# A change to a kernel

A Trainium2 kernel in Tile for eight cores. Each change is traced through the code before it is run; then its result is given, and at the end why.

## The inputs

From the reference program:

~~~python
kernel_name = 'mk_seq_postln_d1_jaxref_r8_d7400a'
~~~

The reference program's inputs, by name, type and shape, before any split over the cores:

~~~text
L0_attn_x: bfloat16 [4, 512, 128]
L0_attn_qkv_w: bfloat16 [384, 128]
L0_attn_qkv_b: bfloat16 [384]
L0_attn_fc_w: bfloat16 [128, 128]
L0_attn_fc_b: bfloat16 [128]
L0_ffn_w1_w: bfloat16 [512, 128]
L0_ffn_w1_s: bfloat16 [512]
L0_ffn_w2_w: bfloat16 [512, 128]
L0_ffn_w2_s: bfloat16 [512]
L0_ffn_h1_w: bfloat16 [512, 512]
L0_ffn_h1_s: bfloat16 [512]
L0_ffn_h2_w: bfloat16 [512, 512]
L0_ffn_h2_s: bfloat16 [512]
L0_ffn_w3_w: bfloat16 [128, 512]
L0_ffn_w3_s: bfloat16 [128]
~~~

## The kernel

This version passes the check below. Lines that stand in the diff are not repeated here, as marked.

~~~python
import contextlib
import math
import concourse.bass as bass
import concourse.tile as tile
from concourse import mybir
from concourse.libnrt import ArmIdentity
from concourse.kernels.custom_comms.operand import get_peer_info
AF = mybir.ActivationFunctionType
OP = mybir.AluOpType
AX = mybir.AxisListType
ENG = mybir.EngineType
F32 = mybir.dt.float32
BF = mybir.dt.bfloat16
SCALE = 8 ** -0.5
EPS = 1e-5
SHIFT = 70.0 / SCALE
ARMS = 128
GROW = 1.0234375
L_MIN = 1e-34
def input_shard_spec():
    batch = ("core_a", "core_b")
    spec = {"L0_attn_x": (batch, None, None)}
    for n in ("w1", "w2"):
        spec[f"L0_ffn_{n}_w"] = (batch, None)
        spec[f"L0_ffn_{n}_s"] = (batch,)
    for n in ("h1", "h2"):
        spec[f"L0_ffn_{n}_w"] = (batch, "hbm")
        spec[f"L0_ffn_{n}_s"] = (batch,)
    return spec
def _rank_addr(arm, r):
    want = arm.logical - arm.logical % 8 + r
    for k in range(ARMS):
        a = ArmIdentity(k, n=ARMS)
        if a.logical == want and a.pa.rid == arm.pa.rid:
            return a.pa
    raise ValueError(want)
def kernel(tc, ins, outs):
# ... lines 38 to 44 stand in the diff
        with contextlib.ExitStack() as spool:
            k.pss = spool.enter_context(tc.psum_pool(name="pss", bufs=2))
            with tc.manual_schedule(engines=order):
                k.start()
                k.front()
            with tc.manual_schedule(engines={ENG.Activation}):
                k.attend()
                spool.close()
                k.clear()
                with tc.collective(replica_groups=[list(range(8))], shared_outs=[k.every[:]], sems=1) as cc, \
                        tc.psum_pool(name="pst", bufs=4, reuse_waits="tile") as k.pst:
                    k.cc = cc
                    k.tail()
        o2 = out[:, :, :].rearrange("b (r p t) e -> p (b r) t e", r=2, p=128)
        nc.sync.dma_start(out=o2[:, 0], in_=k.mine[:])
        nc.sync.dma_start(out=o2[:, 1:8], in_=k.every[:, 1:8])
class _Kernel:
    def __init__(self, tc, nc, ins, cst, wrk, ps, pp):
        self.tc, self.nc, self.ins, self.cst, self.wrk, self.ps, self.pp = tc, nc, ins, cst, wrk, ps, pp
    def c(self, shape, name, dt=BF):
        return self.cst.tile(shape, dt, name=name)
    def ld(self, eng, shape, name, src):
        t = self.c(shape, name)
        eng.dma_start(out=t[:], in_=src)
        return t
    def start(self):
        nc, ins, g, v = self.nc, self.ins, self.nc.gpsimd, self.nc.vector
        self.hb = nc.tensor.partition_id() % 2
        x = ins["L0_attn_x"]
        self.xk = self.ld(nc.sync, [128, 2, 2, 128], "xk", x[0, :, :].rearrange("(h p t) d -> p h t d", h=2, p=128))
        self.wn = self.ld(nc.scalar, [96, 4, 128], "wn", ins["L0_attn_qkv_w"][:, :].rearrange("(c p) d -> p c d", p=96))
        nc.scalar.preload_act_table_set("natural_log_exp_and_others")
        col = lambda n: ins[n].rearrange("(p o) -> p o", p=128)
        self.brow0 = self.ld(nc.sync, [1, 384], "brow0", ins["L0_attn_qkv_b"].rearrange("(o e) -> o e", o=1))
        self.raw = self.c([128, 768], "raw")
        self.sraw = self.c([128, 4], "sraw")
        o = 0
        for i, n in enumerate(("w1", "w2", "h1", "h2")):
            w = ins[f"L0_ffn_{n}_w"]
            nc.sync.dma_start(out=self.raw[:, o:o + w.shape[1]], in_=w[:, :])
            o += w.shape[1]
        for i, n in enumerate(("w1", "w2", "h1", "h2")):
            nc.sync.dma_start(out=self.sraw[:, i:i + 1], in_=col(f"L0_ffn_{n}_s"))
        self.s3 = self.ld(nc.sync, [128, 1], "s3", col("L0_ffn_w3_s"))
        self.n3 = self.ld(nc.sync, [128, 512], "n3", ins["L0_ffn_w3_w"][:, :])
        self.vb = self.c([128, 1], "vb")
        nc.sync.dma_start(out=self.vb[:], in_=ins["L0_attn_qkv_b"].rearrange("(h s j) -> h j s", s=3, j=8)[:, :, 2])
        self.fcw = self.ld(nc.sync, [128, 128], "fcw", ins["L0_attn_fc_w"][:, :])
        self.fcb = self.ld(nc.sync, [128, 1], "fcb", col("L0_attn_fc_b"))
        self.zz = self.c([128, 512], "zz")
        v.memset(self.zz[:], 0.0)
        self.wTp = self.c([128, 2, 8, 32], "wTp")
        v.memset(self.wTp[:], 0.0)
        self.bpad = self.c([1, 8, 32], "bpad")
        v.memset(self.bpad[:], 0.0)
        v.memset(self.bpad[:, :, 16:18], -SHIFT)
        self.one1 = self.c([1, 128], "one1")
# ... lines 102 to 107 stand in the diff
        g.memset(hm[:], 1.0)
        spr = self.c([128, 4, 2], "spr", F32)
        g.memset(spr[:], 0.0)
        self.selN = self.c([128, 4, 32], "selN")
        g.memset(self.selN[:], 0.0)
        g.affine_select(out=ident[:], in_=ident[:], compare_op=OP.not_equal, fill=1.0, base=0,
                        pattern=[[-1, 128]], channel_multiplier=1)
        g.affine_select(out=hm[:], in_=hm[:], compare_op=OP.is_ge, fill=0.0, base=0,
                        pattern=[[-32, 4], [-8, 2]], channel_multiplier=1)
        g.affine_select(out=hm[:], in_=hm[:], compare_op=OP.is_ge, fill=0.0, base=7,
                        pattern=[[32, 4], [8, 2]], channel_multiplier=-1)
        g.affine_select(out=spr[:], in_=spr[:], compare_op=OP.not_equal, fill=1.0, base=-16,
                        pattern=[[-32, 4], [-1, 2]], channel_multiplier=1)
        g.tensor_scalar(self.selN[:, :, 16:18], hm[:], GROW, None, op0=OP.mult)
        self.tiny = self.c([128, 1], "tiny", F32)
        g.memset(self.tiny[:], 1e-30)
        self.eps = self.c([128, 1], "eps", F32)
# ... lines 125 to 130 stand in the diff
        self.nhalf = self.c([128, 1], "nhalf", F32)
# ... lines 132 to 137 stand in the diff
        g.tensor_copy(self.mk[:], hs[:].unsqueeze(2).to_broadcast([128, 8, 128]))
        self.kneg = self.c([128, 1], "kneg", F32)
        v.tensor_reduce(out=self.kneg[:], in_=spr[:].rearrange("p g j -> p (g j)"), axis=AX.X, op=OP.add, negate=True)
    def dummy(self, k, n=256):
        for _ in range(k):
            self.nc.tensor.matmul(self.dm[:, 0:n], lhsT=self.zz[:, 0:128], rhs=self.zz[:, 0:n], start=True, stop=True)
# ... lines 144 to 158 stand in the diff
        for i in range(4):
            pe.transpose(wp[i // 2][:, 96 * (i % 2):96 * (i % 2) + 96], self.wn[:, i, :], ident[0:96, 0:96])
        qp0 = ps.tile([128, 258], F32, name="qp0", tag="o")
        for i in range(2):
            pe.matmul(qp0[:, 256 + i:257 + i], lhsT=self.bpad[:, 4 * i:4 * i + 4].rearrange("o g r -> o (g r)"),
                      rhs=self.one1[:, 0:1], start=True, stop=True)
        wpv = [w[:].rearrange("d (h a s j) -> d s h a j", a=2, s=3, j=8) for w in wp]
        wto = lambda q, i: wTp[:, q, 4 * i:4 * i + 4, 0:16].rearrange("d h (a j) -> d h a j", a=2)
        v.tensor_copy(wto(1, 0), wpv[0][:, 1])
        a.copy(wto(0, 0), wpv[0][:, 0])
        v.tensor_copy(wto(1, 1), wpv[1][:, 1])
        v.tensor_copy(wto(0, 1), wpv[1][:, 0])
        bcol = self.bcol = self.c([128, 2], "bcol", F32)
        v.tensor_copy(bcol[:], qp0[:, 256:258])
        wTv = self.c([128, 128], "wTv")
        for i in range(2):
            a.copy(wTv[:, 64 * i:64 * i + 64].rearrange("d (h j) -> d h j", j=8),
                   wp[i][:].rearrange("d (h s j) -> d s h j", s=3, j=8)[:, 2])
        kT = self.kT = [self.c([128, 512], f"kT{i}") for i in range(2)]
# ... lines 178 to 184 stand in the diff
        def qfin(i, t, src, ct):
            xq = wrk.tile([128, 128], BF, name=f"xq{i}{t}", tag="xq")
            if i == 0:
                v.scalar_tensor_tensor(out=xq[:], in0=src, scalar=bcol[:, 0:1], in1=ct, op0=OP.add, op1=OP.add)
            else:
                v.tensor_tensor(xq[:], src, ct, op=OP.add)
            for hq in range(2):
                v.tensor_tensor(qm[i][t][:, hq], xq[:].unsqueeze(1).to_broadcast([128, 4, 128]),
                                self.mk[:, 4 * hq:4 * hq + 4], op=OP.mult)
        qsq = [self.c([128, 256], f"qsq{i}") for i in range(2)]
        ksq = [self.c([128, 512], f"ksq{i}") for i in range(2)]
        k2 = [self.c([128, 1], f"k2{i}", F32) for i in range(2)]
        kp = self.pss.tile([128, 2, 512], F32, name="kp", tag="s")
        projk(0, kp[:, 0])
        projq(0, qp0[:, 0:256])
        vp = self.pss.tile([128, 2, 512], F32, name="vp", tag="s")
        projk(1, vp[:, 1])
        kn = ps.tile([128, 512], F32, name="kn0", tag="m")
        for w in (slice(0, 256), slice(256, 512)):
            a.activation(ksq[0][:, w], kp[:, 0, w], AF.Square)
            pe.matmul(kn[:, w], lhsT=selN, rhs=ksq[0][:, w], start=True, stop=True)
        a.activation(qsq[0][:], qp0[:, 0:256], AF.Square, bias=bcol[:, 0:1])
        a.activation(kT[0][:], kp[:, 0], AF.Identity, bias=self.kneg[:])
        qn0 = ps.tile([128, 256], F32, name="qn0", tag="m")
        pe.matmul(qn0[:], lhsT=selN, rhs=qsq[0][:], start=True, stop=True)
        v.tensor_reduce(out=k2[0][:], in_=kn[:], axis=AX.X, op=OP.max)
        v.tensor_scalar(kT[1][:], vp[:, 1], self.kneg[:], None, op0=OP.add)
        qp1 = ps.tile([128, 256], F32, name="qp1", tag="m")
        projq(1, qp1[:])
        self.dummy(2)
        for kt in range(4):
            pe.matmul(vp[:, 0, kt * 128:(kt + 1) * 128], lhsT=xT[:, kt * 128:(kt + 1) * 128], rhs=wTv[:], start=True, stop=True)
        lq = [self.c([128, 128], f"lq{t}", F32) for t in range(2)]
        ct = [self.c([128, 128], f"ct{t}") for t in range(2)]
        for t in range(2):
            a.activation(lq[t][:], qn0[:, 128 * t:128 * t + 128], AF.Ln, bias=self.tiny[:], scale=k2[0][:])
            a.activation(ct[t][:], lq[t][:], AF.Exp, scale=0.5)
        a.copy(vaug[:, :, :, 0:8], vp[:, 0].rearrange("p (k h j) -> p k h j", k=4, j=8))
        a.activation(ksq[1][:], kT[1][:], AF.Square)
        self.consts2()
        self.dummy(2)
        self.wprep()
        qfin(0, 0, qp0[:, 0:128], ct[0][:])
        self.S(0)
        self.S(1)
        self.oinit(0)
        self.wevac()
        qs1 = self.c([128, 256], "qs1", F32)
        v.tensor_scalar(qs1[:], qp1[:], bcol[:, 1:2], None, op0=OP.add)
        v.tensor_tensor(qsq[1][:], qs1[:], qs1[:], op=OP.mult)
        kn1 = ps.tile([128, 512], F32, name="kn1", tag="m")
        pe.matmul(kn1[:], lhsT=selN, rhs=ksq[1][:], start=True, stop=True)
        qn1 = ps.tile([128, 256], F32, name="qn1", tag="m")
        pe.matmul(qn1[:], lhsT=selN, rhs=qsq[1][:], start=True, stop=True)
        v.tensor_reduce(out=k2[1][:], in_=kn1[:], axis=AX.X, op=OP.max)
        qk1 = self.c([128, 256], "qk1", F32)
        v.tensor_scalar(qk1[:], qn1[:], k2[1][:], 1e-30, op0=OP.mult, op1=OP.add)
        qfin(0, 1, qp0[:, 128:256], ct[1][:])
        self.share()
        self.attend = lambda: self._attend(locals_)
        locals_ = dict(qfin=qfin, qk1=qk1, qs1=qs1)
    def _attend(self, d):
# ... lines 247 to 304 stand in the diff
    def clear(self):
        e = self.every[:].rearrange("p r t d -> p (r t d)")
        self.nc.gpsimd.tensor_scalar(e[:, 0:512], self.allw[:, 7, 0:512], 0.0, None, op0=OP.mult)
        for w in range(1, 4):
# ... lines 309 to 323 stand in the diff
        engines = [ENG.PE, ENG.Activation, ENG.DVE, ENG.Pool]
        self.good = self.nc.values_load(self.cnt[0:1, 0:1], engines=engines, min_val=0, max_val=256)
    def redo(self):
# ... lines 327 to 346 stand in the diff
    def lnx(self, t, y, nm):
        nc, wrk = self.nc, self.wrk
        j2 = wrk.tile([128, 129], BF, name=f"xj{nm}{t}", tag="j2")
        self.rx = wrk.tile([128, 1], F32, name=f"rx{nm}{t}", tag="rs")
        nc.scalar.activation(j2[:], y[:], AF.Square, scale=128 ** -0.5, accum_out=self.rx[:])
        nc.scalar.activation(self.rx[:], self.rx[:], AF.Ln)
        nc.scalar.activation(self.rx[:], self.rx[:], AF.Exp, scale=-0.5)
    def exact(self, t):
        nc, wrk, pe, v = self.nc, self.wrk, self.nc.tensor, self.nc.vector
        o = self.o[t] = self.ps.tile([128, 512], F32, name=f"xo{t}", tag="o")
        ov = o[:, 0:144].rearrange("p (h j) -> p h j", j=9)
# ... lines 358 to 364 stand in the diff
            v.tensor_tensor(qh[:], qs[:].unsqueeze(1).to_broadcast([128, 8, 128]),
                            self.hm[:].rearrange("p g j -> p (g j)").unsqueeze(2).to_broadcast([128, 8, 128]), op=OP.mult)
            for i in range(0, 8, 2):
                nm = wrk.tile([128, 2], F32, name=f"xm{t}{st}{i}", tag="xm")
                p = wrk.tile([128, 2, 512], BF, name=f"xp{t}{st}{i}", tag="xp")
                tp = self.pst.tile([128, 2, 4, 128], BF, name=f"xt{t}{st}{i}", tag="t")
                pT = wrk.tile([128, 2, 4, 128], BF, name=f"xpT{t}{st}{i}", tag="xpT")
                for j in range(2):
                    s = self.pst.tile([128, 512], F32, name=f"xs{t}{st}{i}{j}", tag="t")
                    pe.matmul(s[:], lhsT=qh[:, i + j], rhs=self.kT[st][:], start=True, stop=True)
                    v.tensor_reduce(out=nm[:, j:j + 1], in_=s[:], axis=AX.X, op=OP.max, negate=True)
                    nc.scalar.activation(p[:, j], s[:], AF.Exp, bias=nm[:, j:j + 1])
                    for k in range(4):
                        pe.transpose(tp[:, j, k], p[:, j, 128 * k:128 * k + 128], self.ident[:])
                v.tensor_copy(pT[:], tp[:])
                for j in range(2):
                    h = 8 * st + i + j
                    for k in range(4):
                        pe.matmul(ov[:, h], lhsT=pT[:, j, k], rhs=self.vaug[:, k, h], start=(k == 0 and h == 0),
                                  stop=(k == 3), skip_group_check=True)
    def consts2(self):
        g, s = self.nc.gpsimd, self
        s.cen = s.c([128, 128], "cen")
        g.tensor_scalar(s.cen[:], s.ident[:], 1.0 / 128, None, op0=OP.subtract)
        s.cen2 = s.c([128, 128], "cen2")
        g.tensor_scalar(s.cen2[:], s.cen[:], 2.0, None, op0=OP.mult)
        s.wt = {}
        f = s.c([128, 4], "sf", F32)
        g.tensor_copy(f[:], s.sraw[:])
        s.ws = s.c([128, 768], "ws")
        for i, (lo, hi) in enumerate(((0, 128), (128, 256), (256, 512), (512, 768))):
            g.tensor_scalar(s.ws[:, lo:hi], s.raw[:, lo:hi], f[:, i:i + 1], 0.5 if i == 1 else 1.0, op0=OP.mult, op1=OP.mult)
        f3 = s.c([128, 1], "sf3", F32)
        g.tensor_copy(f3[:], s.s3[:])
        s.w3s = s.c([128, 512], "ws3")
        g.tensor_scalar(s.w3s[:], s.n3[:], f3[:], None, op0=OP.mult)
    def wprep(self):
        nc = self.nc
        p = self.ps.tile([128, 5, 128], BF, name="pw", tag="m")
        nc.tensor.transpose(p[:, 0], self.ws[:, bass.ds(self.hb * 128, 128)], self.ident[:])
        for i in range(4):
            nc.tensor.transpose(p[:, 1 + i], self.ws[:, 256 + 128 * i:384 + 128 * i], self.ident[:])
        self.myw = self.c([128, 640], "myw")
        self.pw = p
    def wevac(self):
        self.nc.vector.tensor_copy(self.myw[:], self.pw[:].rearrange("p i f -> p (i f)"))
    def share(self):
        tc = self.tc
        self.allw = self.c([128, 8, 640], "allw")
        with tc.collective(replica_groups=[list(range(8))], shared_outs=[self.allw[:]], sems=1) as cc:
            cc.remote_dma_broadcast_einops(self.allw[:], self.myw[:], remote_sem=cc.sems[0], repeat="R p f -> S p R f")
            cc.wait_inc(cc.sems[0], 16, acquire=[self.allw[:]])
    def w12(self, i, c):
        return self.allw[:, 2 * c + i, 0:128]
# ... lines 419 to 460 stand in the diff
        fp = ps.tile([128, 128], F32, name="fp", tag="m")
        nc.tensor.matmul(fp[:], lhsT=self.fcw[:], rhs=self.cen[:], start=True, stop=True)
        fcT = self.wt["fc"] = self.c([128, 128], "fcT")
        nc.vector.tensor_copy(fcT[:], fp[:])
    def bprep(self):
        nc, ps = self.nc, self.ps
        bp = ps.tile([1, 128], F32, name="bp", tag="m")
        nc.tensor.matmul(bp[:], lhsT=self.vb[:], rhs=self.wt["fc"][:], start=True, stop=False)
        nc.tensor.matmul(bp[:], lhsT=self.fcb[:], rhs=self.cen[:], start=False, stop=True)
        self.brow = self.c([1, 128], "brow")
        nc.vector.tensor_copy(self.brow[:], bp[:])
    def w3prep(self):
        nc = self.nc
        p = self.ps.tile([128, 4, 128], F32, name="p3", tag="m")
        w3 = self.w3s
        for k in range(4):
            nc.tensor.matmul(p[:, k], lhsT=w3[:, 128 * k:128 * k + 128], rhs=self.cen[:], start=True, stop=True)
# ... lines 478 to 495 stand in the diff
        tp = ps.tile([128, 128], BF, name=f"tp{t}", tag="m")
        nc.tensor.transpose(tp[:], self.on[t][:].rearrange("p h j -> p (h j)"), self.ident[:])
        self.oT[t] = wrk.tile([128, 128], BF, name=f"oT{t}", tag="oT")
        nc.vector.tensor_copy(self.oT[t][:], tp[:])
    def fc(self, t):
        self.nc.tensor.matmul(self.y[t][:, 0:128], lhsT=self.oT[t][:], rhs=self.wt["fc"][:], start=False, stop=True)
    def rstd(self, t, y, nm):
        nc, wrk = self.nc, self.wrk
        j2 = wrk.tile([128, 129], BF, name=f"j{nm}{t}", tag="j2")
        ss = wrk.tile([128, 1], F32, name=f"ss{nm}{t}", tag="ss")
# ... lines 506 to 556 stand in the diff
                    self.nc.tensor.matmul(ps[hf][:, c], lhsT=self.wh(name, k, 2 * hf + c),
                                          rhs=src[k // 2][:, k % 2], start=(k == 0 and c == 0),
# ... lines 559 to 582 stand in the diff
            r = arm.logical % 8
            if r != 0:
                pi = get_peer_info(arm.pa, _rank_addr(arm, 0))
                cc.remote_dma(every[:, r], mine[:], remote_sem=cc.sems[0], pid=pi.peer_pid,
                              routing_id=pi.peer_routing_id, dma_engine_mask=pi.peer_dma_mask)
            else:
                tot = sum(bin(get_peer_info(_rank_addr(arm, k), arm.pa).peer_dma_mask).count("1") for k in range(1, 8))
                cc.wait_entry_barrier(synchronizes=[every[:]])
                cc.wait_inc(cc.sems[0], tot, acquire=[every[:]])
~~~

## The check

Each version is built for the chip and then run in the instruction-level simulator with its race detector on. The run must end, and the outputs must be finite and agree with the reference within bounds. A version can fail by a data race, a semaphore race, a deadlock, NaN or inf, wrong values, a read of memory that it has not written, or a refusal by the build. The simulator fills memory that was never written with NaN and refuses most reads of bytes that still belong to an earlier tile. Tile gives a tile its slot at its first write; tiles of one tag take their slots in the order in which the code first writes them, while other ready work may be reordered; a deadlock over slots is found when the kernel is built. The race detector takes semaphore waits and drains, with what follows from them, as order. Queue order serves between TensorE's matmuls and transposes, except in the row-tile case below; on another engine it does not order a compute instruction's write after an earlier compute instruction's read, whatever the distance. It also counts as data races, when nothing orders them, two engines on one PSUM bank and 32-partition quadrant, reads included; two matmuls from different row tiles of one tiling mode into one bank and quadrant; and two Pool instructions in which different Q7 cores both read or both write the same 16 partitions, the cores being counted from each operand's start partition. A wait on an engine's compute instruction covers its earlier compute instructions. Most reads of SBUF or PSUM bytes last written under another tensor's name are refused, padding included.

## Change 1, to the kernel above

~~~diff
--- before.py
+++ after.py
@@ -38,7 +38,7 @@
     nc = tc.nc
     out = outs[0]
     with tc.sbuf_pool(name="cst", bufs=1) as cst, tc.sbuf_pool(name="wrk", bufs=2) as wrk, \
-            tc.sbuf_pool(name="pp", bufs=3) as pp, \
+            tc.sbuf_pool(name="pp", bufs=1) as pp, \
             tc.psum_pool(name="ps", bufs=2) as ps:
         order = {ENG.PE, ENG.Activation, ENG.DVE, ENG.Pool, ENG.SP}
         k = _Kernel(tc, nc, ins, cst, wrk, ps, pp)
@@ -102,6 +102,9 @@
         v.memset(self.one1[:], 1.0)
         self.every = self.c([128, 8, 2, 128], "every")
         self.mine = self.c([128, 2, 128], "mine")
+        self.x1T = self.c([128, 256], "x1T")
+        self.r2 = [self.c([128, 2, 256], f"r2{i}") for i in range(2)]
+        self.pt3 = [self.c([128, 1088], f"p{i}") for i in range(3)]
         self.ident = ident = self.c([128, 128], "ident")
         g.memset(ident[:], 0.0)
         hm = self.hm = self.c([128, 4, 2], "hm", F32)
@@ -125,6 +128,10 @@
         g.memset(self.eps[:], EPS)
         self.onesc = self.c([128, 1], "onesc")
         g.memset(self.onesc[:], 1.0)
+        self.lm = self.c([128, 3], "lm", F32)
+        self.onesh = self.c([128, 1], "onesh")
+        g.memset(self.onesh[:], 1.0)
+        g.memset(self.onesh[64:128], 0.0)
         self.lrow = self.c([1, 16, 9], "lrow")
         g.memset(self.lrow[:], 0.0)
         g.memset(self.lrow[:, :, 8:9], 1e-37)
@@ -132,6 +139,8 @@
         g.memset(self.nhalf[:], -0.5)
         self.vaug = self.c([128, 4, 16, 9], "vaug")
         g.memset(self.vaug[:, :, :, 8:9], 1.0)
+        for p in self.pt3:
+            g.memset(p[:, 1024:1088], 0.0)
         hs = self.c([128, 8], "hs")
         g.tensor_tensor(hs[:], hm[:].rearrange("p g j -> p (g j)"), spr[:].rearrange("p g j -> p (g j)"), op=OP.add)
         self.mk = self.c([128, 8, 128], "mk")
@@ -144,15 +153,17 @@
     def front(self):
         nc, ps, wrk, v, a, pe = self.nc, self.ps, self.wrk, self.nc.vector, self.nc.scalar, self.nc.tensor
         ident, wTp, vaug = self.ident, self.wTp, self.vaug
-        self.sp, self.pt, self.o, self.x1T, self.ab, self.on, self.y, self.oT = {}, {}, {}, {}, {}, {}, {}, {}
+        self.dmk = None
+        self.sp, self.pt, self.o, self.ab, self.on, self.y, self.oT, self.x1 = {}, {}, {}, {}, {}, {}, {}, {}
         self.dm = ps.tile([128, 512], F32, name="dm", tag="o")
         pe.matmul(self.dm[:, 0:256], lhsT=self.zz[:, 0:128], rhs=self.zz[:, bass.ds(self.hb * 256, 256)], start=True, stop=True)
         self.dummy(3)
         xp = ps.tile([128, 512], BF, name="xp", tag="m")
         for i in range(4):
             pe.transpose(xp[:, i * 128:(i + 1) * 128], self.xk[:, i // 2, i % 2, :], ident[:])
-        self.xT = xT = self.c([128, 512], "xT")
-        v.tensor_copy(xT[:], xp[:])
+        self.xT = xT = self.c([128, 576], "xT")
+        v.memset(xT[:, 512:576], 0.0)
+        v.tensor_copy(xT[:, 0:512], xp[:])
         a.copy(self.bpad[:, :, 0:16].rearrange("o h (a j) -> o h a j", a=2),
                self.brow0[:].rearrange("o (h a s j) -> o s h a j", a=2, s=3, j=8)[:, 0])
         wp = [ps.tile([128, 192], BF, name="wp0", tag="m"), self.pss.tile([128, 192], BF, name="wp1", tag="s")]
@@ -178,7 +189,7 @@
         qm = self.qm = [[self.c([128, 2, 4, 128], f"qm{i}{t}") for t in range(2)] for i in range(2)]
         selN = self.selN[:].rearrange("p g r -> p (g r)")
         def projk(i, dst):
-            pe.matmul(dst, lhsT=wTp[:, 1, 4 * i:4 * i + 4].rearrange("d g r -> d (g r)"), rhs=xT[:], start=True, stop=True)
+            pe.matmul(dst, lhsT=wTp[:, 1, 4 * i:4 * i + 4].rearrange("d g r -> d (g r)"), rhs=xT[:, 0:512], start=True, stop=True)
         def projq(i, dst):
             pe.matmul(dst, lhsT=wTp[:, 0, 4 * i:4 * i + 4].rearrange("d g r -> d (g r)"),
                       rhs=xT[:, bass.ds(self.hb * 256, 256)], start=True, stop=True)
@@ -247,58 +258,57 @@
         ps, v, a, pe = self.ps, self.nc.vector, self.nc.scalar, self.nc.tensor
         qfin, qk1, qs1 = (d[n] for n in "qfin qk1 qs1".split())
         ct1 = self.c([128, 256], "ct1")
-        def guard_s1_ln():
+        def guard_s1():
             a.activation(qk1[:], qk1[:], AF.Ln)
-        def guard_s1_act():
             a.activation(ct1[:], qk1[:], AF.Exp, scale=0.5)
         def qfin1(t):
             return lambda: qfin(1, t, qs1[:, 128 * t:128 * t + 128], ct1[:, 128 * t:128 * t + 128])
-        acts = {2: guard_s1_ln, 3: guard_s1_act}
+        acts = {2: guard_s1}
         fill = {
-            1: [self.fcprep], 2: [self.w3prep], 3: [self.bprep], 4: [qfin1(0)], 5: [qfin1(1)], 7: [lambda: self.ypre(0)],
-            11: [lambda: self.norm(0)], 12: [lambda: self.fc(0), lambda: self.ln1(0)], 14: [lambda: self.ypre(1)],
+            2: [qfin1(0)], 3: [self.fcprep], 4: [qfin1(1)], 5: [self.bprep], 6: [self.w3prep],
+            8: [lambda: self.ypre(0)], 9: [lambda: self.norm(0), lambda: self.low(0)],
+            10: [lambda: self.onT(0)], 11: [lambda: self.fc(0), lambda: self.ln1(0), lambda: self.ypre(1), lambda: self.norm(1), lambda: self.low(1)],
+            12: [lambda: self.onT(1), lambda: self.x1t(0)], 13: [lambda: self.fc(1), lambda: self.ln1(1), lambda: self.ypre(2)],
+            14: [lambda: self.x1t(1), lambda: self.keep(2)],
         }
-        mid = {14: lambda: self.onT(0)}
         with self.tc.manual_schedule(engines={ENG.PE, ENG.Activation}):
             for n in range(16):
                 self.EX(n)
                 if n in acts:
                     acts[n]()
-                if n == 11:
-                    self.AV(n)
                 if n + 2 < 16:
-                    self.S(n + 2, mid.get(n + 2))
-                if n != 11:
-                    self.AV(n)
+                    self.S(n + 2)
+                self.AV(n)
                 for f in fill.get(n, []):
                     f()
     def tail(self):
         a = self.nc.scalar
         a.preload_act_table_set("gelu_and_others")
-        self.norm(1)
-        self.x1t(0)
-        self.onT(1)
-        self.fc(1)
-        self.keep(self.pt[15], 2)
+        self.norm(2)
+        self.onT(2)
+        self.fc(2)
+        self.low(2)
         self.l12(0)
         self.flag()
-        g0 = self.glu(0)
-        self.ln1(1)
+        def late():
+            with self.tc.high_priority():
+                self.ln1(2)
+                self.x1t(2)
+        g0 = self.glu(0, late)
         p0 = self.hl(0, "h1", g0)
-        self.x1t(1)
         self.l12(1)
+        g1 = self.glu(1)
         r0 = self.gelu(0, "h1", p0)
-        g1 = self.glu(1)
+        p1 = self.hl(1, "h1", g1)
         p0 = self.hl(0, "h2", r0)
-        r0 = self.gelu(0, "h2", p0)
-        p1 = self.hl(1, "h1", g1)
-        f0 = self.fin(0, r0)
         r1 = self.gelu(1, "h1", p1)
+        self.gelu(0, "h2", p0)
+        p1 = self.hl(1, "h2", r1)
+        f0 = self.fin(0)
+        self.gelu(1, "h2", p1)
         self.ln2(0, f0)
-        p1 = self.hl(1, "h2", r1)
-        r1 = self.gelu(1, "h2", p1)
         self.count()
-        f1 = self.fin(1, r1)
+        f1 = self.fin(1)
         self.ln2(1, f1)
         self.redo()
         self.send()
@@ -309,15 +319,11 @@
             self.nc.gpsimd.tensor_copy(e[:, 512 * w:512 * w + 512], e[:, 0:512])
     def flag(self):
         nc, wrk, ps = self.nc, self.wrk, self.ps
-        lm = wrk.tile([128, 2], F32, name="lm", tag="lm")
-        for t in range(2):
-            ov = self.o[t][:, 0:144].rearrange("p (h j) -> p h j", j=9)
-            nc.vector.tensor_reduce(out=lm[:, t:t + 1], in_=ov[:, :, 8], axis=AX.X, op=OP.min)
-        ok = wrk.tile([128, 2], BF, name="ok", tag="ok")
-        nc.vector.tensor_scalar(ok[:], lm[:], L_MIN, None, op0=OP.is_ge)
         cp = ps.tile([1, 1], F32, name="cp", tag="m")
-        for t in range(2):
-            nc.tensor.matmul(cp[:], lhsT=self.onesc[:], rhs=ok[:, t:t + 1], start=(t == 0), stop=(t == 1))
+        ok = wrk.tile([128, 3], BF, name="ok", tag="ok")
+        nc.vector.tensor_scalar(ok[:], self.lm[:], L_MIN, None, op0=OP.is_ge)
+        for t in range(3):
+            nc.tensor.matmul(cp[:], lhsT=(self.onesh if t else self.onesc)[:], rhs=ok[:, t:t + 1], start=(t == 0), stop=(t == 2))
         self.cnt = wrk.tile([1, 1], mybir.dt.int32, name="cnt", tag="cnt")
         nc.vector.tensor_copy(self.cnt[:], cp[:])
     def count(self):
@@ -327,20 +333,22 @@
         tc, nc, wrk = self.tc, self.nc, self.wrk
         mine2 = self.c([128, 2, 128], "mine2")
         with tc.If(self.good < 256):
-            for t in range(2):
+            for t in range(3):
                 self.exact(t)
                 self.norm(t)
                 self.ypre(t)
                 self.onT(t)
                 self.fc(t)
                 self.lnx(t, self.y[t], "a")
-                self.x1 = wrk.tile([128, 128], BF, name=f"xx1{t}", tag="x1")
-                nc.vector.tensor_scalar(self.x1[:], self.y[t][:, 0:128], self.rx[:], None, op0=OP.mult)
+                self.diag(t, self.rx)
+                nc.vector.tensor_copy(self.x1[t][:], self.y[t][:, 0:128])
                 self.x1t(t)
+            for t in range(2):
                 self.l12(t)
                 r = self.gelu(t, "h1", self.hl(t, "h1", self.glu(t)))
-                r = self.gelu(t, "h2", self.hl(t, "h2", r))
-                f = self.fin(t, r)
+                self.gelu(t, "h2", self.hl(t, "h2", r))
+            for t in range(2):
+                f = self.fin(t)
                 self.lnx(t, f, "b")
                 nc.vector.tensor_scalar(mine2[:, t], f[:, 0:128], self.rx[:], None, op0=OP.mult)
             nc.gpsimd.tensor_copy(self.mine[:], mine2[:])
@@ -358,7 +366,7 @@
         for st in range(2):
             qp = self.ps.tile([128, 128], F32, name=f"xqp{t}{st}", tag="m")
             pe.matmul(qp[:], lhsT=self.wTp[:, 0, 4 * st:4 * st + 4].rearrange("d g r -> d (g r)"),
-                      rhs=self.xT[:, bass.ds(self.hb * 256 + t * 128, 128)], start=True, stop=True)
+                      rhs=self.xT[:, bass.ds(self.hb * 256 + self.off[t], 128)], start=True, stop=True)
             qs = wrk.tile([128, 128], BF, name=f"xqs{t}{st}", tag="xqs")
             v.tensor_scalar(qs[:], qp[:], self.bcol[:, st:st + 1], SCALE, op0=OP.add, op1=OP.mult)
             qh = wrk.tile([128, 8, 128], BF, name=f"xqh{t}{st}", tag="xqh")
@@ -419,42 +427,50 @@
     def wh(self, name, k, c):
         o = (128 if name == "h1" else 384) + 128 * (k % 2)
         return self.allw[:, 2 * c + k // 2, o:o + 128]
-    chunks = [(t, st, hq, kp) for st in range(2) for t in range(2) for hq in range(2) for kp in range(2)]
-    def S(self, n, mid=None):
+    off = (0, 128, 192)
+    col = (slice(0, 128), slice(128, 192), slice(192, 256))
+    batch = (slice(0, 192), slice(192, 256))
+    chunks = [(0, 0, h, k) for h in (0, 1) for k in (0, 1)] + [(1, 0, 0, 0), (1, 0, 0, 1)] + \
+        [(0, 1, h, k) for h in (0, 1) for k in (0, 1)] + [(t, st, 0, k) for t, st in ((1, 1), (2, 0), (2, 1)) for k in (0, 1)]
+    def S(self, n):
         t, st, hq, kp = self.chunks[n]
-        sp = self.sp[n] = self.pss.tile([128, 2, 4, 128], F32, name=f"s{n}", tag="s")
+        sp = self.sp[n] = self.pss.tile([128, 1024], F32, name=f"s{n}", tag="s")
+        qm = self.qm[st]
         for kk in range(2):
             k0 = (2 * kp + kk) * 128
-            if kk == 1 and mid:
-                mid()
-            self.nc.tensor.matmul(sp[:, kk], lhsT=self.kT[st][:, k0:k0 + 128], rhs=self.qm[st][t][:, hq], start=True, stop=True)
+            dst = sp[:, 512 * kk:512 * kk + 512]
+            if t == 0:
+                rhs = qm[0][:, hq]
+                dst = dst.rearrange("p (h q) -> p h q", h=4)
+            else:
+                o = self.off[t] - 128
+                rhs = qm[1][:].rearrange("p a g q -> p (a g) q")[:, :, o:o + 64]
+                dst = dst.rearrange("p (h q) -> p h q", h=8)
+            self.nc.tensor.matmul(dst, lhsT=self.kT[st][:, k0:k0 + 128], rhs=rhs, start=True, stop=True)
     def EX(self, n):
-        self.pt[n] = self.pp.tile([128, 2, 4, 128], BF, name=f"p{n}", tag="p")
-        self.nc.scalar.activation(self.pt[n][:], self.sp[n][:], AF.Exp, scale=SCALE)
+        self.pt[n] = self.pt3[n % 3]
+        self.nc.scalar.activation(self.pt[n][:, 0:1024], self.sp[n][:], AF.Exp, scale=SCALE)
     def oinit(self, t):
         self.o[t] = self.ps.tile([128, 512], F32, name=f"o{t}", tag="o")
         self.nc.tensor.matmul(self.o[t][:, 0:144], lhsT=self.one1[:, 0:128], rhs=self.lrow[:].rearrange("o h j -> o (h j)"),
                               start=True, stop=False, skip_group_check=True)
-    def keep(self, src, k):
-        dm = self.ps.tile([128, 512], F32, name="dmk", tag="o")
-        w = src[:]
-        if len(w.shape) == 4:
-            w = w[:, 0].rearrange("p h q -> p (h q)")
-        else:
-            w = w.rearrange("p c q -> p (c q)")
-        n = w.shape[1]
+    def keep(self, k):
+        if self.dmk is None:
+            self.dmk = self.ps.tile([128, 512], F32, name="dmk", tag="o")
         for _ in range(k):
-            self.nc.tensor.matmul(dm[:, 0:n], lhsT=self.zz[:, 0:128], rhs=w, start=True, stop=True)
+            self.nc.tensor.matmul(self.dmk[:], lhsT=self.zz[:, 0:128], rhs=self.zz[:], start=True, stop=True)
     def AV(self, n):
         t, st, hq, kp = self.chunks[n]
         if t not in self.o:
             self.oinit(t)
         ov = self.o[t][:, 0:144].rearrange("p (h j) -> p h j", j=9)
+        nh, w = (4, 128) if t == 0 else (8, 64)
         for kk in range(2):
-            for hh in range(4):
+            for hh in range(nh):
                 h = 8 * st + 4 * hq + hh
                 kt = 2 * kp + kk
-                self.nc.tensor.matmul(ov[:, h], lhsT=self.pt[n][:, kk, hh], rhs=self.vaug[:, kt, h],
+                q0 = 512 * kk + w * hh
+                self.nc.tensor.matmul(ov[:, h], lhsT=self.pt[n][:, q0:q0 + 128], rhs=self.vaug[:, kt, h],
                                       start=False, stop=(kt == 3), skip_group_check=True)
     def fcprep(self):
         nc, ps = self.nc, self.ps
@@ -478,18 +494,21 @@
         w = self.wt["3"] = self.c([128, 4, 128], "T3")
         nc.vector.tensor_copy(w[:], p[:])
     def norm(self, t):
-        nc, wrk, ps = self.nc, self.wrk, self.ps
+        nc, wrk = self.nc, self.wrk
         ov = self.o[t][:, 0:144].rearrange("p (h j) -> p h j", j=9)
+        self.on[t] = wrk.tile([128, 16, 8], BF, name=f"on{t}", tag="on")
         rc = wrk.tile([128, 16, 1], F32, name=f"rc{t}", tag="rc")
         nc.vector.reciprocal(rc[:], ov[:, :, 8:9])
-        on = wrk.tile([128, 16, 8], BF, name=f"on{t}", tag="on")
-        nc.vector.tensor_tensor(on[:], ov[:, :, 0:8], rc[:].to_broadcast([128, 16, 8]), op=OP.mult)
-        self.on[t] = on
+        nc.vector.tensor_tensor(self.on[t][:], ov[:, :, 0:8], rc[:].to_broadcast([128, 16, 8]), op=OP.mult)
+    def low(self, t):
+        ov = self.o[t][:, 0:144].rearrange("p (h j) -> p h j", j=9)
+        self.nc.vector.tensor_reduce(out=self.lm[:, t:t + 1], in_=ov[:, :, 8], axis=AX.X, op=OP.min)
     def ypre(self, t):
         nc, ps = self.nc, self.ps
         y = self.y[t] = ps.tile([128, 129], F32, name=f"y{t}", tag="m")
         nc.vector.memset(y[:, 128:129], (128 * EPS) ** 0.5)
-        nc.tensor.matmul(y[:, 0:128], lhsT=self.xT[:, bass.ds(self.hb * 256 + t * 128, 128)], rhs=self.cen2[:], start=True, stop=False)
+        nc.tensor.matmul(y[:, 0:128], lhsT=self.xT[:, bass.ds(self.hb * 256 + self.off[t], 128)], rhs=self.cen2[:],
+                         start=True, stop=False)
         nc.tensor.matmul(y[:, 0:128], lhsT=self.one1[:, 0:128], rhs=self.brow[:], start=False, stop=False)
     def onT(self, t):
         nc, wrk, ps = self.nc, self.wrk, self.ps
@@ -506,51 +525,70 @@
         nc.scalar.activation(j2[:], y[:], AF.Square, scale=128 ** -0.5, accum_out=ss[:])
         rs = wrk.tile([128, 1], F32, name=f"rs{nm}{t}", tag="rs")
         nc.gpsimd.tensor_tensor(rs[:], ss[:], self.nhalf[:], op=OP.pow)
-        return rs
+        ys = wrk.tile([128, 128], BF, name=f"ys{nm}{t}", tag="ys")
+        nc.scalar.copy(ys[:], y[:, 0:128])
+        return rs, ys
+    def diag(self, t, rs):
+        self.x1[t] = self.wrk.tile([128, 128], BF, name=f"ys{t}", tag="ys")
+        self.dg = self.wrk.tile([128, 128], BF, name=f"dg{t}", tag="dg")
+        self.nc.vector.tensor_scalar(self.dg[:], self.ident[:], rs[:], None, op0=OP.mult)
     def ln1(self, t):
         nc, wrk = self.nc, self.wrk
-        if t == 0:
-            st = wrk.tile([128, 6], F32, name="st", tag="st")
+        if t < 2:
+            st = wrk.tile([128, 6], F32, name=f"st{t}", tag="st")
             nc.vector.bn_stats(st[:], self.y[t][:, 0:128])
-            mv = wrk.tile([128, 2], F32, name="mv", tag="mv")
+            mv = wrk.tile([128, 2], F32, name=f"mv{t}", tag="mv")
             nc.vector.bn_aggr(mv[:], st[:])
             nc.vector.tensor_scalar(mv[:, 1:2], mv[:, 1:2], EPS, None, op0=OP.add)
-            rs = wrk.tile([128, 1], F32, name="rs0", tag="rs")
+            rs = wrk.tile([128, 1], F32, name=f"rs{t}", tag="rs")
             nc.gpsimd.tensor_tensor(rs[:], mv[:, 1:2], self.nhalf[:], op=OP.pow)
+            ys = wrk.tile([128, 128], BF, name=f"ys{t}", tag="ys")
+            nc.vector.tensor_copy(ys[:], self.y[t][:, 0:128])
         else:
-            rs = self.rstd(t, self.y[t], "a")
-        self.x1 = wrk.tile([128, 128], BF, name=f"x1{t}", tag="x1")
-        nc.vector.tensor_scalar(self.x1[:], self.y[t][:, 0:128], rs[:], None, op0=OP.mult)
+            rs, ys = self.rstd(t, self.y[t], "a")
+        self.diag(t, rs)
+        self.x1[t] = ys
     def x1t(self, t):
-        nc, wrk, ps = self.nc, self.wrk, self.ps
-        tp = ps.tile([128, 128], BF, name=f"xtp{t}", tag="m")
-        nc.tensor.transpose(tp[:], self.x1[:], self.ident[:])
-        self.x1T[t] = wrk.tile([128, 128], BF, name=f"x1T{t}", tag="x1T")
-        nc.vector.tensor_copy(self.x1T[t][:], tp[:])
+        nc, ps, w = self.nc, self.ps, 64 if t else 128
+        tp = ps.tile([128, 128], F32, name=f"xtp{t}", tag="m")
+        nc.tensor.matmul(tp[:, 0:w], lhsT=self.x1[t][:], rhs=self.dg[:, 0:w], start=True, stop=True)
+        nc.vector.tensor_copy(self.x1T[:, self.col[t]], tp[:, 0:w])
     def l12(self, t):
-        a = [self.pst.tile([128, 2, 128], F32, name=f"a{t}{hf}", tag="t") for hf in range(2)]
-        b = [(self.ps if t else self.pst).tile([128, 4, 128], F32, name=f"b{t}", tag="m" if t else "t")]
-        b = [b[0][:, 0:2], b[0][:, 2:4]]
+        w = self.batch[t].stop - self.batch[t].start
+        a = [self.pst.tile([128, 2, w], F32, name=f"a{t}{hf}", tag="t") for hf in range(2)]
+        if t == 0:
+            b = [self.pst.tile([128, 2, w], F32, name=f"b{t}{hf}", tag="t") for hf in range(2)]
+            b = [x[:] for x in b]
+        else:
+            b = self.ps.tile([128, 4, w], F32, name=f"b{t}", tag="m")
+            b = [b[:, 0:2], b[:, 2:4]]
         for i, dst, hf in ((0, a[0], 0), (0, a[1], 1), (1, b[0], 0), (1, b[1], 1)):
             for c in range(2):
-                self.nc.tensor.matmul(dst[:, c], lhsT=self.w12(i, 2 * hf + c), rhs=self.x1T[t][:], start=True, stop=True)
-        self.ab[t] = a, b
-    def glu(self, t):
+                self.nc.tensor.matmul(dst[:, c], lhsT=self.w12(i, 2 * hf + c), rhs=self.x1T[:, self.batch[t]], start=True, stop=True)
+        self.ab[t] = a, b, w
+    def glu(self, t, hook=None):
         nc, wrk = self.nc, self.wrk
-        a, b = self.ab[t]
-        new = lambda n, hf, dt: wrk.tile([128, 2, 128], dt, name=f"{n}{t}{hf}", tag=f"{n}{hf}")
+        a, b, w = self.ab[t]
+        new = lambda n, hf, dt: wrk.tile([128, 2, w], dt, name=f"{n}{t}{hf}", tag=f"{n}{hf}{t}")
         th = [new("th", hf, F32) for hf in range(2)]
         u, bs, gt = ([new(n, hf, BF) for hf in range(2)] for n in ("u", "bs", "g"))
-        for hf in range(2):
+        def tanh(hf):
             nc.scalar.activation(th[hf][:], a[hf][:], AF.Tanh, scale=0.5)
-        for hf in range(2):
+        def side(hf):
             nc.scalar.copy(bs[hf][:], b[hf])
+        def prod1(hf):
             nc.vector.scalar_tensor_tensor(out=u[hf][:], in0=th[hf][:], scalar=1.0, in1=a[hf][:], op0=OP.add, op1=OP.mult)
-        for hf in range(2):
+        def prod2(hf):
             nc.vector.tensor_tensor(gt[hf][:], u[hf][:], bs[hf][:], op=OP.mult)
+        tanh(0), tanh(1), side(0)
+        if hook:
+            hook()
+        side(1)
+        prod1(0), prod1(1), prod2(0), prod2(1)
         return gt
     def hl(self, t, name, src):
-        ps = [self.pst.tile([128, 2, 128], F32, name=f"h{name}{t}{hf}", tag="t") for hf in range(2)]
+        w = self.batch[t].stop - self.batch[t].start
+        ps = [self.pst.tile([128, 2, w], F32, name=f"h{name}{t}{hf}", tag="t") for hf in range(2)]
         for ks, hf in (((0, 1), 0), ((0, 1), 1), ((2, 3), 0), ((2, 3), 1)):
             for k in ks:
                 for c in range(2):
@@ -559,24 +597,30 @@
                                           stop=(k == 3), skip_group_check=True)
         return ps
     def gelu(self, t, name, p):
+        w = self.batch[t].stop - self.batch[t].start
         rs = []
         for hf in range(2):
-            r = self.wrk.tile([128, 2, 128], BF, name=f"r{name}{t}{hf}", tag=f"r{name}{hf}")
-            self.nc.scalar.activation(r[:], p[hf][:], AF.Gelu)
-            rs.append(r)
+            if name == "h1":
+                r = self.wrk.tile([128, 2, w], BF, name=f"r{name}{t}{hf}", tag=f"r{name}{hf}{t}")
+                rs.append(r)
+                dst = r[:]
+            else:
+                dst = self.r2[hf][:, :, self.batch[t]]
+            self.nc.scalar.activation(dst, p[hf][:], AF.Gelu)
         return rs
-    def fin(self, t, src):
+    def fin(self, t):
         nc = self.nc
+        tok = slice(128 * t, 128 * t + 128)
         f = self.ps.tile([128, 129], F32, name=f"f{t}", tag="o")
         nc.vector.memset(f[:, 128:129], (128 * EPS) ** 0.5)
-        nc.tensor.matmul(f[:, 0:128], lhsT=self.x1T[t][:], rhs=self.cen[:], start=True, stop=False)
+        nc.tensor.matmul(f[:, 0:128], lhsT=self.x1T[:, tok], rhs=self.cen[:], start=True, stop=False)
         for k in range(4):
-            nc.tensor.matmul(f[:, 0:128], lhsT=src[k // 2][:, k % 2], rhs=self.wt["3"][:, k], start=False, stop=(k == 3))
+            nc.tensor.matmul(f[:, 0:128], lhsT=self.r2[k // 2][:, k % 2, tok], rhs=self.wt["3"][:, k], start=False, stop=(k == 3))
         return f
     def ln2(self, t, f):
         nc, wrk = self.nc, self.wrk
-        rs = self.rstd(t, f, "b")
-        nc.vector.tensor_scalar(self.mine[:, t], f[:, 0:128], rs[:], None, op0=OP.mult)
+        rs, fs = self.rstd(t, f, "b")
+        nc.vector.tensor_scalar(self.mine[:, t], fs[:], rs[:], None, op0=OP.mult)
     def send(self):
         tc, cc, every, mine = self.tc, self.cc, self.every, self.mine
         for arm in tc.SwitchCoreId([ENG.Pool], n=ARMS):
~~~

### Trace

1. Hunks in order:
 - Pool `pp` goes to 1 buffer and loses its only printed use.
 - New constants: `x1T` [128,256], `r2` ×2, `pt3` ×3 of 1088 columns, `lm`, `onesh` (two Pool memsets), and zero pads in `pt3`.
 - `xT` widens to 576, with a pad memset.
 - `attend` gets a new fill schedule, and `tail` a new order with a hook.
 - `flag` uses three columns; `redo` has three token tiles.
 - `chunks`, `S`, `EX`, `AV` split tokens 128/64/64. `keep` uses one `dmk` tile.
 - `low` is split from `flag`, `ypre` takes `off`, `rstd` also returns `ys`, and `diag` is new.
 - `x1t` becomes a matmul; `l12`, `glu`, `hl`, `gelu` take widths 192/64; `fin` and `ln2` change.

2. Chunks: 0-3 are (t0,st0), 4-5 (t1,st0), 6-9 (t0,st1), 10-11 (t1,st1), 12-13 (t2,st0), 14-15 (t2,st1), 16 in all. For t=0 the moving operand is `qm[0][:, hq]`, 4×128. For t=1,2 it is `qm[1]` viewed as 8×128, columns 0:64 or 64:128, giving 8×64. Each is 512 columns into one bank of the two-bank `s` tile. Heads in `AV` are 8·st+4·hq+hh; with hq=0 and hh 0..7 they cover the same eight.

3. Is `qm` written in time? S(4) at n=2 needs `qm[0][1]`, from `qfin(0, 1, ...)` in `front`. S(6) at n=4 needs `qm[1][0]`, written by `qfin1(0)` at n=2 after `guard_s1`. S(10) at n=8 needs `qm[1][1]`, written at n=4. All precede their reads.

4. Does `self.pt[n][:, q0:q0 + 128]` read unwritten bytes? The last start is 512+448=960, so it ends at 1088. Columns 1024:1088 are zeroed by Pool, and `EX` writes 0:1024. At kk=0, hh=7 it reads 448:576, inside the EX output. Output rows 64..127 for t=1,2 therefore hold finite sums. Slot reuse: EX(3) writes `pt3[0]` after AV(0), a tracked write after read; PE issues AV(0) before anything needing EX(3), so there is no cycle.

5. Do those rows leak? `x1t` computes x1ᵀ times `dg[:, 0:64]`. Rows 64..127 of that slice are zero, and 0 times a finite value is 0. `xT` with hb=1 and off 192 ends at 256+192+128=576, the new width, and 512:576 is zeroed. With hb=0 real tokens are read. The rows stay finite, with variance plus EPS positive.

6. Count: `onesc` gives 128 for t=0 and `onesh` gives 64 for each of t=1,2, total 256. This matches `self.good < 256`. `lm` columns are written by `low(0)` at n=9, `low(1)` at n=11 and `low(2)` in `tail`, before `flag()` reads them.

7. Tag `o`, two slots, before `redo`: dm, qp0, o0, o1, o2, dmk, f0, f1. o1 starts at AV(4), after qp0's last read in `front`. o2 starts at AV(12); o0's last readers are `norm(0)`/`low(0)` at n=9. dmk at n=14 follows `norm(1)`/`low(1)` at n=11. f0 and f1 follow dmk's last matmul and `low(2)`. No later-queued work is needed for an earlier slot.

8. Tag `m`, two slots, after `front` and before `redo`: fp, bp, p3, y0, tp0, y1, tp1, xtp0, y2, xtp1, tp2, cp, xtp2, b1. y1 (n=11) uses tp0's slot once `oT` is copied. tp1 uses y0's after the `ys` copy in `ln1(0)`. xtp0 uses tp1's, and y2 xtp0's. xtp1 takes y1's after `ln1(1)`, tp2 xtp1's, and cp tp2's. xtp2 needs y2 or cp freed. At most two are live at once. The hook sits between `side(0)` and `side(1)`; its ACT Square needs only `fc(2)`, issued earlier. High priority does not change first-write order within a tag. No cycle.

9. Does `x1t` take the right `self.dg`? ln1(0) n=11, x1t(0) n=12, ln1(1) n=13, x1t(1) n=14, ln1(2) then x1t(2) in the hook. Each matches. `diag` also creates a `ys` tile that `ln1` overrides with `self.x1[t] = ys`. That tile is never written there, so it takes no slot. In `redo` it is written by `tensor_copy` before `x1t`.

10. Tag `t`, four slots: a0×2 and b0×2 at [128,2,192], 1536 bytes each, one bank each. hl(0,h1) and a1 reuse them after `glu(0)`; hl(1,h1) and hl(0,h2) follow `glu(1)` and `gelu(0, "h1", p0)`. In `hl` only the k=0, c=0 matmul has start; c=1 begins at column `w` (192 for t=0, 64 for t=1) on cleared bits and overwrites, as the Trainium skill describes for groups in one bank. l12(0) reads x1T 0:192, from t0 and t1; l12(1) reads 192:256 after x1t(2).

11. `fin(0)` reads `r2` 0:128, from batch 0. `fin(1)` reads 128:256, from both batches, after `gelu(1, "h2", p1)`. `keep` has no printed caller with the old signature.

12. Pool pair: `g.memset(self.onesh[:], 1.0)` then `g.memset(self.onesh[64:128], 0.0)`. Counted from each operand's start, partitions 64..79 belong to core 4 in the first and core 0 in the second: different cores write the same 16 partitions. The Trainium skill's GPSIMD page says consecutive Pool instructions are no barrier between Q7 cores, and asks for a wait on the producer's semaphore where the second reads partitions that a different core wrote in the first. Is there one between these two writes? Both writes go through a tracked tile and overlap, so a write-after-write dependency is recorded and Tile owns the semaphores. This closes if that edge becomes a wait; no printed line skips it.

13. Operands: all new Pool instructions touch SBUF only. `ys` copies read PSUM on ACT or DVE with one input. `tensor_scalar` on `fs` has fp32 scalars and starts at partition 0. Space growth is a few KiB, partly offset by the `pp` tiles.

14. The riskiest new access is the second `onesh` memset, closed by the tracked overlap on one tile. Next is the overrun read in `AV`, closed by the memset of 1024:1088. No certain fault was found; a pass is the forecast, with a race on `onesh` as the alternative.

Verdict before the run: it passes the check (chance of passing: 70 in 100).

### Result

The version passed the check.

## Why change 1 passed

A near version read memory that it had not written, or went out of bounds:

~~~text
concourse.bass_interp.WorkerFailure: Worker process crashed during simulation: 2 (exit code 1), 4 (exit code 1), 6 (exit code 1), 8 (exit code 1)
Worker 2 raised RuntimeError: Attempt to read data for sbuf tensor xT_210 (id: 43) accessed memory that's partially uninitialized
(The other workers' errors are in this exception's `raised`, and on stderr.)
~~~

From that version to this one:

~~~diff
--- before.py
+++ after.py
@@ -163,4 +163,5 @@
             pe.transpose(xp[:, i * 128:(i + 1) * 128], self.xk[:, i // 2, i % 2, :], ident[:])
         self.xT = xT = self.c([128, 576], "xT")
+        v.memset(xT[:, 512:576], 0.0)
         v.tensor_copy(xT[:, 0:512], xp[:])
         a.copy(self.bpad[:, :, 0:16].rearrange("o h (a j) -> o h a j", a=2),
~~~

The easiest place to break is the third token tile. With `off = (0, 128, 192)`, `ypre(2)` reads `self.xT[:, bass.ds(self.hb * 256 + self.off[t], 128)]`. For hb=0 that is columns 192:320, all real tokens. For hb=1 it is 448:576, while `v.tensor_copy(xT[:, 0:512], xp[:])` writes only up to 512. The last 64 columns have one writer, `v.memset(xT[:, 512:576], 0.0)`.

That memset is the only line that differs from the near version, which stopped with "xT_210 ... partially uninitialized". The four failing workers, 2, 4, 6 and 8, are likely the four cores with hb=1; the message does not name the reading instruction. `exact(2)` in `redo` reads the same span, but the message does not show that it ran.

The deciding rule comes from the stated check and the message: most reads of unwritten bytes are refused, even where the result is discarded. Here rows 64 to 127 of the tile are surplus. The zeros keep them finite, and `rhs=self.dg[:, 0:w]` with w=64 multiplies them by zero. Without written bytes the read itself fails, and a NaN there would survive a product with zero. What a chip would hold in those columns is not run.

The trace in hindsight. The forecast was right. Step 5 decided it: it computed 256+192+128=576 and matched it to the zeroed 512:576. Step 14 ranked other accesses higher, though the near version failed on this one.

Step 13 is false in "Space growth is a few KiB". The per-`t` tags in `glu` add 4096 bytes for `th` and 6144 for `u`, `bs` and `g`. The `r` tags and `r2` together add 2048, the new `dg` tag 512, `pt3` over the old `pp` tiles 384, and `xT` 128; `x1T` and `ys` only replace the old `x1T` and `x1` tags at the same size. That is 13312 bytes, 13 KiB, small constants and padding aside.

Step 12 rested on an assumed wait between the two `onesh` memsets. The pass settles that the detector found them ordered in this build. The pass also settles the slot orders and the fit in space for this build.

To carry over. When a change makes a fixed 128-column read start at a later offset, compute its last column for each `partition_id() % 2` value and find the line that writes the columns beyond the data, even if their results are discarded.
